# A change to a kernel

A Trainium2 kernel in raw Bass. Each change is traced through the code before it is run; then its result is given, and at the end why.

## The inputs

From the reference program:

~~~python
kernel_name = 'mk_prb_d1_jaxref_r8_7f3f34'
~~~

The reference program's inputs, by name, type and shape:

~~~text
L0_attn_X: float32 [8, 512, 128]
L0_attn_W_q: float32 [128, 128]
L0_attn_W_k: float32 [32, 128]
L0_attn_W_v: float32 [32, 128]
L0_attn_W_o: float32 [128, 128]
L0_ffn_centroids: float32 [8, 128]
L0_ffn_gamma: float32 [8, 128]
L0_ffn_beta: float32 [8, 128]
L0_ffn_W1: float32 [8, 512, 128]
L0_ffn_b1: float32 [8, 512]
L0_ffn_W2: float32 [8, 128, 512]
L0_ffn_b2: float32 [8, 128]
~~~

## The kernel

This version passes the check below. Parts that the changes do not touch are left out, as marked.

~~~python
from contextlib import ExitStack
import numpy as np
import concourse.bass as bass
from concourse import mybir
F32 = mybir.dt.float32
BF16 = mybir.dt.bfloat16
I32 = mybir.dt.int32
ALU = mybir.AluOpType
ACT = mybir.ActivationFunctionType
AX = mybir.AxisListType.X
P = 128
NB = 8
NI = 4
NK = NB * NI
S = 512
D = 128
NH = 16
NG = 4
E = 8
F = 512
EPS = 1e-5
SCALE = 1.0 / float(np.sqrt(np.float32(8)))
NT = (NK * P + E * (P - 1)) // P
ROW = 1168
C_W1, C_W2, C_G, C_B, C_B1, C_B2 = 0, 512, 1024, 1025, 1026, 1040
K_ID, K_MASK, K_TRI, K_ONE, K_COS, K_SIN = 0, 128, 256, 384, 512, 768
K_IE, K_IE8, K_J, K_T, K_P, K_Z, K_TOK = 1024, 1032, 1040, 1072, 1112, 1113, 1145
KW = 1177
XW = D + 2
NY = NK * P + NT * P
SPLIT = [(a, c) for a in range(3) for c in range(3)]
MROW = 96
class Flow:
    ENGINES = ("sync", "gpsimd", "scalar", "tensor", "vector")
    def __init__(self, nc, ctx):
        self.nc, self.ctx = nc, ctx
        self.queue = {e: [] for e in self.ENGINES}
        self.count, self.sems = {}, {}
        self.waited = {e: {} for e in self.ENGINES}
    def mark(self, sem, step):
        if sem not in self.sems:
            self.sems[sem] = self.ctx.enter_context(self.nc.semaphore(sem))
            self.count[sem] = 0
        self.count[sem] += step
        return sem, self.count[sem]
    def wait(self, eng, after):
        for m in after:
            if m is not None and self.waited[eng].get(m[0], 0) < m[1]:
                self.waited[eng][m[0]] = m[1]
                self.queue[eng].append(lambda e, s=self.sems[m[0]], v=m[1]: e.wait_ge(s, v))
    def do(self, eng, fn, after=(), sem=None, step=1):
        self.wait(eng, after)
        if sem is None:
            self.queue[eng].append(fn)
            return None
        m = self.mark(sem, step)
        self.queue[eng].append(lambda e, s=self.sems[sem]: fn(e).then_inc(s, step))
        return m
    def dma(self, eng, fn, after=(), sem=None):
        return self.do(eng, fn, after, sem, 16)
    def run(self, block):
        for name in self.ENGINES:
            def body(e, q=self.queue[name]):
                for f in q:
                    f(e)
            (block.sync if name == "sync" else block.gpsimd if name == "gpsimd" else block.scalar if name == "scalar"
             else block.tensor if name == "tensor" else block.vector)(body)
def build(nc, X_d, wq_d, wkv_d, wo_d, cen_d, tab_d, cst_d, out_d):
    with ExitStack() as ctx:
        fl = Flow(nc, ctx)
        do, dma = fl.do, fl.dma
        def sb(name, shape, dt=F32):
            return ctx.enter_context(nc.sbuf_tensor(name, shape, dt))
        def ps(name, shape, dt=F32):
            return ctx.enter_context(nc.psum_tensor(name, shape, dt))
        def dram(name, shape, dt=F32):
            return nc.dram_tensor(name, shape, dt, kind="Internal").ap()
        xs_d = dram("xs_d", (NT * P, XW))
        ys_d = dram("ys_d", (NY, D))
        qd = [dram(f"qd{b}", (P, 3, S), BF16) for b in range(NB)]
        kd = [dram(f"kd{b}", (32, 3, S), BF16) for b in range(NB)]
        cst = sb("cst", [P, KW])
        idf = cst[:, K_ID:K_ID + P]
        idb = sb("idb", [P, P], BF16)
        maskb = sb("maskb", [P, P], BF16)
        trib = sb("trib", [P, P], BF16)
        oneb = sb("oneb", [P, P], BF16)
        cosT = cst[:, K_COS:K_COS + 256].rearrange("p (i c) -> p i c", i=NI)
        sinT = cst[:, K_SIN:K_SIN + 256].rearrange("p (i c) -> p i c", i=NI)
        wq = sb("wq", [P, P])
        wkv = sb("wkv", [P, 64])
        wo = sb("wo", [P, P])
        cen = sb("cen", [P, E])
        X = sb("X", [P, NK, D])
        xn = sb("xn", [P, 2, NI, D])
        xh = sb("xh", [P, NK, XW])
        xr = sb("xr", [P, 2, NI, D])
        rt = sb("rt", [P, 2, NI, 64])
        xnT = sb("xnT", [P, S])
        xrT = sb("xrT", [P, S])
        qp = sb("qp", [P, 2, 3, S], BF16)
        kp = sb("kp", [32, 2, 3, S], BF16)
        qr = sb("qr", [P, S])
        kr = sb("kr", [32, S])
        Qop = sb("Qop", [P, 2, NH, S], BF16)
        Kop = sb("Kop", [P, 2, NG, S], BF16)
        V = sb("V", [P, NK, NG, 32])
        PT = [sb(f"PT{i}", [P, 4 * 1280]) for i in range(2)]
        st1, st2 = sb("st1", [P, NK, 6]), sb("st2", [P, NK, 6])
        mv1, mv2 = sb("mv1", [P, NK, 2]), sb("mv2", [P, NK, 2])
        rs1, rs2 = sb("rs1", [P, NK]), sb("rs2", [P, NK])
        mx = sb("mx", [P, 2, NI, 4])
        nm = sb("nm", [P, 2, NI, 2, 4], BF16)
        mT = sb("mT", [8, 2, S], BF16)
        O = sb("O", [P, 2, S])
# ... lines 116 to 133 left out
        posi = sb("posi", [P, NK], I32)
        widx = sb("widx", [P, NT], I32)
        MX = [ps(f"MX{i}", [P, 512]) for i in range(2)]
        SC = [ps(f"SC{i}", [P, 512]) for i in range(2)]
        PV = ps("PV", [P, 512])
        MI = [ps(f"MI{i}", [P, 512]) for i in range(3)]
        mi_n = [0]
        mi_free = [[], [], []]
        def misc():
            k = mi_n[0] % 3
            mi_n[0] += 1
            return k
        x_in = []
        for b in range(NB):
            x_in.append(dma("sync", lambda e, b=b: e.dma_start(
                X[:, NI * b:NI * b + NI, :], X_d[b].rearrange("(i p) d -> p i d", p=P)), sem=f"l_x{b}"))
            if b == 0:
                l_c = dma("sync", lambda e: e.dma_start(cst[:, :], cst_d), sem="l_cst")
                for t, s in ((cen, cen_d), (wq, wq_d), (wkv, wkv_d), (wo, wo_d)):
                    l_w = dma("sync", lambda e, t=t, s=s: e.dma_start(t[:, :], s), sem="l_w")
        consts = None
        for t, k in ((idb, K_ID), (maskb, K_MASK), (trib, K_TRI), (oneb, K_ONE)):
            consts = do("scalar", lambda e, t=t, k=k: e.activation(t[:, :], cst[:, k:k + P], ACT.Copy),
                        [l_c], "consts")
        do("gpsimd", lambda e: e.memset(Kop[:, :, :, :].bitcast(F32), 0.0), sem="clr")
        do("gpsimd", lambda e: e.memset(Qop[:, 0, :, :].bitcast(F32), 0.0), sem="clr")
        z_o = do("gpsimd", lambda e: e.memset(Qop[:, 1, :, :].bitcast(F32), 0.0), sem="clr")
        z_k = do("vector", lambda e: e.memset(Kop[MROW:MROW + 2, :, :, :], 1.0), [z_o], "v_one")
        z_v = do("gpsimd", lambda e: e.memset(V[:, :, :, :], 1.0), sem="clr")
        blank = PT[1][:, 0:NT * XW].rearrange("p (t d) -> p t d", t=NT)
        z = do("gpsimd", lambda e: e.memset(blank, 0.0), sem="clr")
        z = do("gpsimd", lambda e: e.tensor_scalar(
            blank[:, :, D], cst[:, K_T:K_T + NT], float(P), cst[:, K_P:K_P + 1], ALU.mult, ALU.add), [z, l_c], "clr")
        z = do("gpsimd", lambda e: e.tensor_scalar(blank[:, :, D], blank[:, :, D], float(NK * P), None, ALU.add),
               [z], "clr")
        zero_x = dma("sync", lambda e: e.dma_start(xs_d.rearrange("(t p) d -> p t d", p=P), blank), [z], "zx")
        z = do("gpsimd", lambda e: e.memset(xh[:, :, D + 1], 0.0), sem="clr")
        z_tok = do("gpsimd", lambda e: e.tensor_copy(xh[:, :, D], cst[:, K_TOK:K_TOK + NK]), sem="clr")
        st = {}
        def rstd(rs, mv, k0, after):
            r = rs[:, k0:k0 + NI]
            a = do("vector", lambda e: e.tensor_scalar(r, mv[:, k0:k0 + NI, 1], EPS, None, ALU.add), [after], "v_ln")
            a = do("scalar", lambda e: e.activation(r, r, ACT.Sqrt), [a], "a_ln")
            return do("vector", lambda e: e.reciprocal(r, r), [a], "v_ln")
        def norm(b):
            k0, u = NI * b, b % 2
            ks = range(k0, k0 + NI)
            for k in ks:
                a = do("vector", lambda e, k=k: e.bn_stats(st1[:, k, :], X[:, k, :]), [x_in[b]], "v_ln")
            for k in ks:
                a2 = do("vector", lambda e, k=k: e.bn_aggr(mv1[:, k, :], st1[:, k, :]), [a], "v_ln")
            a = rstd(rs1, mv1, k0, a2)
            for k in ks:
                a2 = do("vector", lambda e, k=k: e.tensor_scalar(
                    xn[:, u, k - k0, :], X[:, k, :], mv1[:, k, 0:1], rs1[:, k:k + 1], ALU.subtract, ALU.mult),
                    [a] + st.get(("xn", u), []), "v_ln")
            st["n", b] = a2
            for k in ks:
                a = do("vector", lambda e, k=k: e.bn_stats(st2[:, k, :], xn[:, u, k - k0, :]), [a2], "v_ln")
            for k in ks:
                a2 = do("vector", lambda e, k=k: e.bn_aggr(mv2[:, k, :], st2[:, k, :]), [a], "v_ln")
            a = rstd(rs2, mv2, k0, a2)
            for k in ks:
                st["h", b] = do("gpsimd", lambda e, k=k: e.tensor_scalar(
                    xh[:, k, 0:D], xn[:, u, k - k0, :], mv2[:, k, 0:1], rs2[:, k:k + 1], ALU.subtract, ALU.mult),
                    [a], "g_xh")
            st["xs", b] = do("gpsimd", lambda e: e.tensor_tensor(
                X[:, k0:k0 + NI, :], X[:, k0:k0 + NI, :], xn[:, u, :, :], ALU.add), [st["n", b]], "g_xs")
            m = misc()
            for i in range(NI):
                t = do("tensor", lambda e, i=i: e.transpose(MI[m][:, i * P:i * P + P], xn[:, u, i, :], idf),
                       [l_c, st["n", b]] + mi_free[m], "p_xnT")
            c = do("scalar", lambda e: e.activation(xnT[:, :], MI[m][:, :], ACT.Copy),
                   [t, st.get("xnT")], "a_xnT")
            mi_free[m] = [c]
            m2 = misc()
            for i in range(NI):
                t = do("tensor", lambda e, i=i: e.matmul(MI[m2][:, i * E:i * E + E], xnT[:, i * P:i * P + P],
                                                         cen[:, :], start=True, stop=True),
                       [c, l_w] + mi_free[m2], "p_sc")
            st["xnT"] = t
            r = do("vector", lambda e: e.tensor_copy(
                sc[:, k0:k0 + NI, :], MI[m2][:, 0:NI * E].rearrange("p (i c) -> p i c", i=NI)), [t], "v_sc")
            mi_free[m2] = [r]
            st["sc"] = r
        def rope(b, eng):
            u = b % 2
            v = xn[:, u, :, :].rearrange("p i (c two) -> p i c two", two=2)
            xe, xo = v[:, :, :, 0], v[:, :, :, 1]
            lo, hi = xr[:, u, :, 0:64], xr[:, u, :, 64:128]
            sem = "v_rope" if eng == "vector" else "g_rope"
            w = [st["n", b], l_c] + st.get(("xr", u), [])
            do(eng, lambda e: e.tensor_tensor(lo, xe, cosT, ALU.mult), w, sem)
            a = do(eng, lambda e: e.tensor_tensor(rt[:, u, :, :], xo, sinT, ALU.mult), w, sem)
            a = do(eng, lambda e: e.tensor_tensor(lo, lo, rt[:, u, :, :], ALU.subtract), [a], sem)
            do(eng, lambda e: e.tensor_tensor(hi, xe, sinT, ALU.mult), sem=sem)
            a = do(eng, lambda e: e.tensor_tensor(rt[:, u, :, :], xo, cosT, ALU.mult), [a], sem)
            a = do(eng, lambda e: e.tensor_tensor(hi, hi, rt[:, u, :, :], ALU.add), [a], sem)
            st["r", b] = a
            st["xn", u] = [a, st["h", b], st["xs", b]]
        def project(b):
            u, k0 = b % 2, NI * b
            m = misc()
            for i in range(NI):
                t = do("tensor", lambda e, i=i: e.transpose(MI[m][:, i * P:i * P + P], xr[:, u, i, :], idf),
                       [l_c, st["r", b]] + mi_free[m], "p_xrT")
            st["xr", u] = [t]
            c = do("scalar", lambda e: e.activation(xrT[:, :], MI[m][:, :], ACT.Copy),
                   [t, st.get("xrT")], "a_xrT")
            mi_free[m] = [c]
            mq, mk, mv = misc(), misc(), misc()
            tq = do("tensor", lambda e: e.matmul(MI[mq][:, :], wq[:, :], xrT[:, :], start=True, stop=True),
                    [c, l_w] + mi_free[mq], "p_q")
            tk = do("tensor", lambda e: e.matmul(MI[mk][0:32, :], wkv[:, 0:32], xrT[:, :], start=True, stop=True),
                    mi_free[mk], "p_q")
            for i in range(NI):
                tv = do("tensor", lambda e, i=i: e.matmul(MI[mv][:, i * 32:i * 32 + 32], xrT[:, i * P:i * P + P],
                                                          wkv[:, 32:64], start=True, stop=True), mi_free[mv], "p_q")
            st["xrT"] = tv
            ends = []
            for t, src, part, rem, n, key in ((tq, MI[mq], qp, qr, P, "q"), (tk, MI[mk], kp, kr, 32, "k")):
                w = [t, st.get((key, u))]
                a = do("scalar", lambda e, part=part, src=src, n=n: e.activation(
                    part[0:n, u, 0, :], src[0:n, :], ACT.Copy), w, "a_sp")
                v = do("vector", lambda e, part=part, src=src, n=n, rem=rem: e.tensor_tensor(
                    rem[0:n, :], src[0:n, :], part[0:n, u, 0, :], ALU.subtract), [a, st.get((key, "r"))], "v_sp")
                ends.append(v)
                a = do("scalar", lambda e, part=part, n=n, rem=rem: e.activation(
                    part[0:n, u, 1, :], rem[0:n, :], ACT.Copy), [v], "a_sp")
                v = do("vector", lambda e, part=part, n=n, rem=rem: e.tensor_tensor(
                    part[0:n, u, 2, :], rem[0:n, :], part[0:n, u, 1, :], ALU.subtract), [a], "v_sp")
                st[key, "r"] = v
                dst = qd[b] if key == "q" else kd[b]
                st[key, u] = dma("sync", lambda e, part=part, n=n, dst=dst: e.dma_start(dst, part[0:n, u, :, :]),
                                 [v], f"st_{key}{u}")
            mi_free[mq], mi_free[mk] = [ends[0]], [ends[1]]
            st["V", b] = do("vector", lambda e: e.tensor_copy(
                V[:, k0:k0 + NI, :, 0:8], MI[mv][:, 0:P].rearrange("p (i g d) -> p i g d", i=NI, g=NG)),
                [tv, z_v], "v_v")
            mi_free[mv] = [st["V", b]]
        def operands(b):
            u = b % 2
            free = [z_k] + [st.get(("scored", b - 2, g)) for g in range(NG)]
            for r, (a, c) in enumerate(SPLIT):
                dma("sync", lambda e, r=r, a=a: e.dma_start(
                    Qop[8 * r:8 * r + 8, u, :, :], qd[b][:, a, :].rearrange("(h d) t -> d h t", d=8)),
                    [st["q", u]] + free, f"ld_op{u}")
                st["op", b] = dma("sync", lambda e, r=r, c=c: e.dma_start(
                    Kop[8 * r:8 * r + 8, u, :, :], kd[b][:, c, :].rearrange("(g d) t -> d g t", d=8)),
                    [st["k", u]], f"ld_op{u}")
        def route():
            seq = lambda fn, after=(), eng="vector": do(eng, fn, list(after), "v_rt")
            bc = lambda a: a.unsqueeze(2).to_broadcast([P, NK, E])
            kc = lambda o, n: cst[:, o:o + n]
            a = seq(lambda e: e.tensor_reduce(smx[:, :], sc[:, :, :], AX, ALU.max), [st["sc"], l_c])
            x = do("scalar", lambda e: e.activation(ea[:, :], smx[:, :], ACT.Exp, scale=-1.0), [a], "a_al")
            a = seq(lambda e: e.tensor_tensor(eq[:, :, :], sc[:, :, :], bc(smx[:, :]), ALU.is_equal), [a])
# ... lines 291 to 319 left out
            a = seq(lambda e: e.tensor_tensor(incl[:, :, :], MI[m][:, 0:256].rearrange("p (k c) -> p k c", c=E),
                                              incl[:, :, :], ALU.add), [a])
            mi_free[m] = [a]
            a = seq(lambda e: e.tensor_tensor(incl[:, :, :], incl[:, :, :], oh[:, :, :], ALU.mult), [a])
            a = seq(lambda e: e.tensor_reduce(posf[:, :], incl[:, :, :], AX, ALU.add), [a])
            st["pos"] = seq(lambda e: e.tensor_copy(posi[:, :], posf[:, :]), [a])
            a = seq(lambda e: e.tensor_tensor(
                cmpt[:, :, :], kc(K_T, NT).unsqueeze(2).to_broadcast([P, NT, E]),
                tend[:, :].unsqueeze(1).to_broadcast([P, NT, E]), ALU.is_ge), [a3])
            a = seq(lambda e: e.tensor_reduce(et[:, :], cmpt[:, :, :], AX, ALU.add), [a])
            a = seq(lambda e: e.tensor_scalar(et[:, :], et[:, :], float(E - 1), float(P), ALU.min, ALU.mult), [a])
            a = seq(lambda e: e.tensor_scalar(et[:, :], et[:, :], kc(K_P, 1), None, ALU.add), [a])
            st["widx"] = seq(lambda e: e.tensor_copy(widx[:, :], et[:, :]), [a])
        def weights(t):
            st["wt", t] = dma("gpsimd", lambda e: e.indirect_dma_start(
                out=wt[t % 2][:, :], out_offset=None, in_=tab_d,
                in_offset=bass.IndirectOffsetOnAxis(ap=widx[:, t:t + 1], axis=0)),
                [st["widx"], st.get(("y", t - 2)), st.get(("hh", t - 2))], f"ld_wt{t % 2}")
        def scatter():
            for k in range(NK):
                st["scat"] = dma("gpsimd", lambda e, k=k: e.indirect_dma_start(
                    out=xs_d, out_offset=bass.IndirectOffsetOnAxis(ap=posi[:, k:k + 1], axis=0),
                    in_=xh[:, k, :], in_offset=None),
                    [st["pos"], zero_x, z_tok] + [st["h", b] for b in range(NB)], "scat")
        def load_tile(t):
            st["xt", t] = dma("sync", lambda e: e.dma_start(xt[t % 2][:, :], xs_d[t * P:t * P + P, :]),
                              [st["scat"], st.get(("xT", t - 2)), st.get(("tid", t - 2))], f"ld_xt{t % 2}")
        def ffn_in(t):
            m = misc()
            p = do("tensor", lambda e: e.transpose(MI[m][:, 0:P], xt[t % 2][:, 0:D], idf), [st["xt", t]] + mi_free[m],
                   "p_xT")
            st["xT", t] = p
            w = wt[t % 2]
            st["hT", t] = do("vector", lambda e: e.tensor_scalar(
                hT[:, t % 2, :], MI[m][:, 0:P], w[:, C_G:C_G + 1], w[:, C_B:C_B + 1], ALU.mult, ALU.add),
                [p, st["wt", t], st.get(("h", t - 2, "mm"))], "v_hT")
            mi_free[m] = [st["hT", t]]
            st["tid", t] = do("vector", lambda e: e.tensor_copy(tid[:, t % 2:t % 2 + 1], xt[t % 2][:, D:D + 1]),
                              [st.get(("yst", t - 2))], "v_tid")
        def ffn_up(t):
            m, w = misc(), wt[t % 2]
            for c in range(4):
                p = do("tensor", lambda e, c=c: e.matmul(
                    MI[m][:, c * P:c * P + P], w[:, C_W1 + c * P:C_W1 + c * P + P], hT[:, t % 2, :],
                    start=True, stop=True), [st["hT", t], st["wt", t]] + mi_free[m], "p_h")
            st["h", t, "mm"] = p
            for c in range(4):
                a = do("scalar", lambda e, c=c: e.activation(
                    h1[:, t % 2, c, :], MI[m][:, c * P:c * P + P], ACT.Relu, bias=w[:, C_B1 + c:C_B1 + c + 1]),
                    [p, st.get(("ymm", t - 2))], "a_h")
            mi_free[m] = [a]
            st["hh", t] = a
        def ffn_down(t):
            m, w = misc(), wt[t % 2]
            for c in range(4):
                p = do("tensor", lambda e, c=c: e.matmul(
                    MI[m][:, 0:D], h1[:, t % 2, c, :], w[:, C_W2 + c * P:C_W2 + c * P + P], start=(c == 0),
                    stop=(c == 3)), [st["hh", t]] + mi_free[m], "p_y")
            st["ymm", t] = p
            st["y", t] = a = do("vector", lambda e: e.tensor_tensor(
                yt[:, t % 2, :], MI[m][:, 0:D], w[:, C_B2:C_B2 + D], ALU.add), [p, st.get(("yst", t - 2))], "v_y")
            mi_free[m] = [a]
        def ffn_out(t):
            st["yst", t] = dma("gpsimd", lambda e: e.indirect_dma_start(
                out=ys_d, out_offset=bass.IndirectOffsetOnAxis(ap=tid[:, t % 2:t % 2 + 1], axis=0),
                in_=yt[:, t % 2, :], in_offset=None), [st["y", t], st["tid", t]], f"st_y{t % 2}")
            if t + 2 < NT:
                weights(t + 2)
                load_tile(t + 2)
        mxn, scn = [0], [0]
        mx_free, sc_free = [None, None], [None, None]
        def max_units(n):
            b, g = n // NG, n % NG
            u, q = b % 2, n % 2
            def unit(i, hs):
                def emit():
                    k = mxn[0] % 2
                    mxn[0] += 1
                    w = (i + 1) * P
                    for j, h in enumerate(hs):
                        do("tensor", lambda e, j=j, h=h: e.matmul(
                            MX[k][:, j * w:j * w + w], Qop[0:MROW, u, 4 * g + h, i * P:i * P + P],
                            Kop[0:MROW, u, g, 0:w], start=True, stop=False), [st["op", b], mx_free[k]])
                        t = do("tensor", lambda e, j=j: e.matmul(
                            MX[k][:, j * w + i * P:j * w + w], idb[:, :], maskb[:, :], start=False, stop=True),
                            [consts], sem="p_mx")
                    mx_free[k] = do("vector", lambda e: e.tensor_reduce(
                        mx[:, q, i, hs[0]:hs[0] + len(hs)],
                        MX[k][:, 0:w * len(hs)].rearrange("p (h t) -> p h t", t=w), AX, ALU.max),
                        [t, st.get(("nm", n - 2))], "v_mx")
                    st["mx", n] = mx_free[k]
                return emit
            return ([unit(3, [h]) for h in range(4)] + [unit(2, [h]) for h in range(4)]
                    + [unit(1, [0, 1]), unit(1, [2, 3]), unit(0, [0, 1, 2, 3])])
        def max_split(n):
            q = n % 2
            a = do("vector", lambda e: e.tensor_scalar(nm[:, q, :, 0, :], mx[:, q, :, :], -1.0, None, ALU.mult),
                   [st["mx", n], st.get(("mTp", n - 2))], "v_nm")
            st["nm", n] = do("vector", lambda e: e.scalar_tensor_tensor(
                out=nm[:, q, :, 1, :], in0=mx[:, q, :, :], scalar=-1.0, in1=nm[:, q, :, 0, :], op0=ALU.mult,
                op1=ALU.subtract), [a], "v_nm")
        def max_rows(n):
            b, g = n // NG, n % NG
            u, q, m = b % 2, n % 2, misc()
            pt = MI[m][:, :].bitcast(BF16)
            for i in range(NI):
                t = do("tensor", lambda e, i=i: e.transpose(
                    pt[0:8, i * P:i * P + P], nm[:, q, i, :, :].rearrange("p a h -> p (a h)"), idb[:, :]),
                    [st["nm", n]] + mi_free[m], "p_mT")
            st["mTp", n] = t
            a = do("scalar", lambda e: e.activation(mT[:, q, :], pt[0:8, 0:S], ACT.Copy), [t, st.get(("m", n - 2))], "a_mT")
            mi_free[m] = [a]
            for r in range(2):
                st["m", n] = dma("sync", lambda e, r=r: e.dma_start(
                    Qop[MROW + r:MROW + r + 1, u, 4 * g:4 * g + 4, :], mT[4 * r:4 * r + 4, q, :]),
                    [a, st.get(("scored", b - 2, g)), z_o], f"ld_m{q}")
        OFF = [0, 2048, 2048 + 1536, 2048 + 1536 + 1024]
        def score_units(n):
            b, g = n // NG, n % NG
            u, q = b % 2, n % 2
            def unit(j, hs, last):
                def emit():
                    k = scn[0] % 2
                    scn[0] += 1
                    w = S - j * P
                    o = OFF[j] + hs[0] * w
                    t = do("tensor", lambda e: e.matmul(
                        SC[k][:, 0:w * len(hs)].rearrange("p (h s) -> p h s", s=w),
                        Kop[:, u, g, j * P:j * P + P], Qop[:, u, 4 * g + hs[0]:4 * g + hs[0] + len(hs), j * P:S],
                        start=True, stop=True), [st["m", n], st["op", b], sc_free[k]], "p_sc2")
                    st["scored", b, g] = t
                    sc_free[k] = do("scalar", lambda e: e.activation(
                        PT[q][:, o:o + w * len(hs)], SC[k][:, 0:w * len(hs)], ACT.Exp, scale=SCALE),
                        [t, st.get(("pv", n - 2))], "a_ex")
                    if last:
                        blk = PT[q][:, OFF[j]:OFF[j] + 4 * w].rearrange("p (h s) -> p h s", s=w)[:, :, 0:P]
                        st["P", n, j] = do("gpsimd", lambda e: e.affine_select(
                            out=blk, in_=blk, compare_op=ALU.is_ge, fill=0.0, base=0,
                            pattern=[[0, 4], [1, P]], channel_multiplier=-1), [sc_free[k]], "g_mask")
                return emit
            return ([unit(0, [h], h == 3) for h in range(4)] + [unit(1, [h], h == 3) for h in range(4)]
                    + [unit(2, [0, 1], False), unit(2, [2, 3], True), unit(3, [0, 1, 2, 3], True)])
# ... lines 462 to 464 left out
            def unit(j):
                def emit():
                    w = S - j * P
                    for h in range(4):
                        t = do("tensor", lambda e, h=h: e.matmul(
                            PV[32 * h:32 * h + 32, j * P:S], V[:, NI * b + j, g, :],
                            PT[q][:, OFF[j] + h * w:OFF[j] + h * w + w], start=(j == 0), stop=(j == 3),
                            skip_group_check=True),
                            [st["P", n, j], st["V", b], st.get(("O", n - 1))], "p_pv")
                    st["pv", n] = t
                    if j == 3:
                        st["O", n] = do("scalar", lambda e: e.activation(O[:, q, :], PV[:, :], ACT.Copy),
                                        [t, st.get(("Ot", n - 2))], "a_O")
                return emit
# ... lines 479 to 493 left out
        def mix(b):
# ... lines 495 to 508 left out
            st["acc", b] = do("vector", lambda e: e.tensor_tensor(xv, MI[m2][:, :], xv, ALU.add),
                              [t, st["xs", b]], "v_acc")
            mi_free[m2] = [st["acc", b]]
        def load_y(b):
            st["yg", b] = dma("sync", lambda e: e.dma_start(
                xh[:, NI * b:NI * b + NI, 0:D], ys_d[b * S:b * S + S, :].rearrange("(i p) d -> p i d", p=P)),
                [st["yst", NT - 1], st["yst", NT - 2], st["scat"]], f"ld_yg{b}")
        def finish(b):
            for i in range(NI):
                k = NI * b + i
                a = do("vector", lambda e, k=k, i=i: e.scalar_tensor_tensor(
                    out=X[:, k, :], in0=xh[:, k, 0:D], scalar=alpha[:, k:k + 1], in1=X[:, k, :], op0=ALU.mult,
                    op1=ALU.add), [st["yg", b], st["alpha"], st["acc", b]], "v_fin")
            st["fin", b] = a
            st["out"] = dma("sync", lambda e: e.dma_start(
                out_d[b].rearrange("(i p) d -> p i d", p=P), X[:, NI * b:NI * b + NI, :]), [a], "st_out")
        NS = NB * NG
        norm(0)
        rope(0, "vector")
        project(0)
        operands(0)
        todo = []
        def first():
            weights(0)
            weights(1)
            load_tile(0)
            load_tile(1)
        for t in range(NT):
            todo += [lambda t=t: ffn_in(t), lambda t=t: ffn_up(t), lambda t=t: ffn_down(t), lambda t=t: ffn_out(t)]
        side = {}
        for b in range(1, NB):
            side[b - 1, 0] = [lambda b=b: norm(b)]
            side[b - 1, 3] = [lambda b=b: rope(b, "gpsimd")]
            side[b, 2] = [lambda b=b: project(b)]
        side[NB, 0] = [route]
        side[NB, 6] = [scatter, first]
        for b in range(1, NB):
            side.setdefault((max(4 * b - 2, 2), 8), []).append(lambda b=b: operands(b))
        FIRST, LAST = NB + 2, NS + 1
        per = len(todo) / (11 * (LAST - FIRST))
        owed = 0.0
        for r in range(NS + 5):
            mxu = max_units(r) if r < NS else []
            scu = score_units(r - 2) if 0 <= r - 2 < NS else []
            pvu = pv_units(r - 3) if 0 <= r - 3 < NS else []
            for s in range(11):
                if s == 1 and 0 <= r - 1 < NS:
                    max_rows(r - 1)
                if s < len(scu):
                    scu[s]()
                if s < len(mxu):
                    mxu[s]()
                if s % 3 == 0 and pvu:
                    pvu[s // 3]()
                if s == 2 and 0 <= r - 4 < NS:
                    heads(r - 4)
                if s == 5 and 0 <= r - 4 < NS and (r - 4) % NG == NG - 1:
# ... lines 566 to 587 left out
        for b in range(NB):
            if ("fin", b) not in st:
                finish(b)
        fl.wait("sync", [st["out"], st["yst", NT - 1], st["yst", NT - 2], st["scat"], zero_x,
                         st["q", 0], st["q", 1], st["k", 0], st["k", 1]])
        fl.run(ctx.enter_context(nc.Block()))
def kernel(**inputs):
    import concourse.bacc as bacc
    from concourse.bass_utils import run_bass_kernel_spmd
    a = {k[3:]: np.asarray(v) for k, v in inputs.items()}
    f32 = np.float32
    tab = np.zeros((E, P, ROW), f32)
    tab[:, :, C_W1:C_W1 + F] = a["ffn_W1"].transpose(0, 2, 1)
    tab[:, :, C_W2:C_W2 + F] = a["ffn_W2"].transpose(0, 2, 1).reshape(E, 4, P, D).transpose(0, 2, 1, 3).reshape(E, P, F)
    tab[:, :, C_G] = a["ffn_gamma"]
    tab[:, :, C_B] = a["ffn_beta"]
    tab[:, :, C_B1:C_B1 + 4] = a["ffn_b1"].reshape(E, 4, P).transpose(0, 2, 1)
    tab[:, :, C_B2:C_B2 + D] = a["ffn_b2"][:, None, :]
    cst = np.zeros((P, KW), f32)
    p = np.arange(P)
    cst[:, K_ID:K_ID + P] = np.eye(P)
    cst[:, K_MASK:K_MASK + P] = np.where(p[None, :] > p[:, None], -1e30, 0.0)
    cst[:, K_TRI:K_TRI + P] = p[:, None] < p[None, :]
    cst[:, K_ONE:K_ONE + P] = 1.0
    theta = (f32(1.0) / f32(10000.0) ** (np.arange(64, dtype=f32) / f32(64))).astype(f32)
    ang = np.arange(S, dtype=f32)[:, None] * theta[None, :]
    for k, fn in ((K_COS, np.cos), (K_SIN, np.sin)):
        cst[:, k:k + 256] = fn(ang).astype(f32).reshape(NI, P, 64).transpose(1, 0, 2).reshape(P, 256)
    cst[:, K_IE:K_IE + E] = np.arange(E)
    cst[:, K_IE8:K_IE8 + E] = np.arange(E) + 8
    cst[:, K_J:K_J + 32] = np.arange(32) * P
    cst[:, K_T:K_T + NT] = np.arange(NT)
    cst[:, K_P] = p
    cst[:, K_TOK:K_TOK + NK] = np.arange(NK)[None, :] * P + p[:, None]
    arrays = {
        "X": a["attn_X"],
# ... lines 624 to 632 left out
    args = [nc.dram_tensor(k, v.shape, mybir.dt.from_np(v.dtype), kind="ExternalInput").ap() for k, v in arrays.items()]
    out = nc.dram_tensor("out", (NB, S, D), F32, kind="ExternalOutput").ap()
# ... lines 635 to 638 left out
~~~

## The check

Each version is built for the chip and then run in the instruction-level simulator with its race detector on. The run must end, and the outputs must be finite and agree with the reference within bounds. A version can fail by a data race, a semaphore race, a deadlock, NaN or inf, wrong values, a read of memory that it has not written, or a refusal by the build. The simulator fills memory that was never written with NaN and refuses most reads of bytes that still belong to an earlier tile.

## Change 1, to the kernel above

~~~diff
--- before.py
+++ after.py
@@ -23,9 +23,9 @@
 NT = (NK * P + E * (P - 1)) // P
 ROW = 1168
 C_W1, C_W2, C_G, C_B, C_B1, C_B2 = 0, 512, 1024, 1025, 1026, 1040
-K_ID, K_MASK, K_TRI, K_ONE, K_COS, K_SIN = 0, 128, 256, 384, 512, 768
+K_ID, K_TRI, K_ONE, K_COS, K_SIN, K_MASK = 0, 128, 256, 512, 768, 1177
 K_IE, K_IE8, K_J, K_T, K_P, K_Z, K_TOK = 1024, 1032, 1040, 1072, 1112, 1113, 1145
-KW = 1177
+KW = 1177 + 512
 XW = D + 2
 NY = NK * P + NT * P
 SPLIT = [(a, c) for a in range(3) for c in range(3)]
@@ -82,7 +82,6 @@
         cst = sb("cst", [P, KW])
         idf = cst[:, K_ID:K_ID + P]
         idb = sb("idb", [P, P], BF16)
-        maskb = sb("maskb", [P, P], BF16)
         trib = sb("trib", [P, P], BF16)
         oneb = sb("oneb", [P, P], BF16)
         cosT = cst[:, K_COS:K_COS + 256].rearrange("p (i c) -> p i c", i=NI)
@@ -92,7 +91,6 @@
         wo = sb("wo", [P, P])
         cen = sb("cen", [P, E])
         X = sb("X", [P, NK, D])
-        xn = sb("xn", [P, 2, NI, D])
         xh = sb("xh", [P, NK, XW])
         xr = sb("xr", [P, 2, NI, D])
         rt = sb("rt", [P, 2, NI, 64])
@@ -152,14 +150,16 @@
                 for t, s in ((cen, cen_d), (wq, wq_d), (wkv, wkv_d), (wo, wo_d)):
                     l_w = dma("sync", lambda e, t=t, s=s: e.dma_start(t[:, :], s), sem="l_w")
         consts = None
-        for t, k in ((idb, K_ID), (maskb, K_MASK), (trib, K_TRI), (oneb, K_ONE)):
+        for t, k in ((idb, K_ID), (trib, K_TRI), (oneb, K_ONE)):
             consts = do("scalar", lambda e, t=t, k=k: e.activation(t[:, :], cst[:, k:k + P], ACT.Copy),
                         [l_c], "consts")
-        do("gpsimd", lambda e: e.memset(Kop[:, :, :, :].bitcast(F32), 0.0), sem="clr")
-        do("gpsimd", lambda e: e.memset(Qop[:, 0, :, :].bitcast(F32), 0.0), sem="clr")
-        z_o = do("gpsimd", lambda e: e.memset(Qop[:, 1, :, :].bitcast(F32), 0.0), sem="clr")
-        z_k = do("vector", lambda e: e.memset(Kop[MROW:MROW + 2, :, :, :], 1.0), [z_o], "v_one")
-        z_v = do("gpsimd", lambda e: e.memset(V[:, :, :, :], 1.0), sem="clr")
+        z_v0 = do("gpsimd", lambda e: e.memset(V[:, 0:NI, :, :], 1.0), sem="clr")
+        z_k, z_q = [], []
+        for u in range(2):
+            z = do("gpsimd", lambda e, u=u: e.memset(Kop[:, u, :, :].bitcast(F32), 0.0), sem="clr")
+            z_k.append(do("gpsimd", lambda e, u=u: e.memset(Kop[MROW:MROW + 2, u, :, :], 1.0), [z], "clr"))
+            z_q.append(do("gpsimd", lambda e, u=u: e.memset(Qop[:, u, :, :].bitcast(F32), 0.0), [z_k[u]], "clr"))
+        z_v = do("gpsimd", lambda e: e.memset(V[:, NI:NK, :, :], 1.0), sem="clr")
         blank = PT[1][:, 0:NT * XW].rearrange("p (t d) -> p t d", t=NT)
         z = do("gpsimd", lambda e: e.memset(blank, 0.0), sem="clr")
         z = do("gpsimd", lambda e: e.tensor_scalar(
@@ -167,50 +167,63 @@
         z = do("gpsimd", lambda e: e.tensor_scalar(blank[:, :, D], blank[:, :, D], float(NK * P), None, ALU.add),
                [z], "clr")
         zero_x = dma("sync", lambda e: e.dma_start(xs_d.rearrange("(t p) d -> p t d", p=P), blank), [z], "zx")
-        z = do("gpsimd", lambda e: e.memset(xh[:, :, D + 1], 0.0), sem="clr")
+        do("gpsimd", lambda e: e.memset(xh[:, :, D + 1], 0.0), sem="clr")
         z_tok = do("gpsimd", lambda e: e.tensor_copy(xh[:, :, D], cst[:, K_TOK:K_TOK + NK]), sem="clr")
         st = {}
-        def rstd(rs, mv, k0, after):
-            r = rs[:, k0:k0 + NI]
-            a = do("vector", lambda e: e.tensor_scalar(r, mv[:, k0:k0 + NI, 1], EPS, None, ALU.add), [after], "v_ln")
+        def stats(which, b0, b1):
+            dst, mv = (st1, mv1) if which == 1 else (st2, mv2)
+            ks = range(NI * b0, NI * b1)
+            for k in ks:
+                src = X[:, k, :] if which == 1 else xh[:, k, 0:D]
+                a = do("vector", lambda e, k=k, src=src: e.bn_stats(dst[:, k, :], src),
+                       [x_in[k // NI] if which == 1 else st["n", k // NI]], "v_ln")
+            for k in ks:
+                a2 = do("vector", lambda e, k=k: e.bn_aggr(mv[:, k, :], dst[:, k, :]), [a], "v_ln")
+            if which == 1:
+                invert(1, b0, b1, a2)
+            st["mv", which] = a2
+        def invert(which, b0, b1, after):
+            mv, rs = (mv1, rs1) if which == 1 else (mv2, rs2)
+            r = rs[:, NI * b0:NI * b1]
+            a = do("vector", lambda e: e.tensor_scalar(r, mv[:, NI * b0:NI * b1, 1], EPS, None, ALU.add), [after],
+                   "v_ln")
             a = do("scalar", lambda e: e.activation(r, r, ACT.Sqrt), [a], "a_ln")
-            return do("vector", lambda e: e.reciprocal(r, r), [a], "v_ln")
+            a = do("vector", lambda e: e.reciprocal(r, r), [a], "v_ln")
+            for b in range(b0, b1):
+                st["rs", which, b] = a
+        def stats2(b):
+            stats(2, b, b + 1)
+        def rstd2():
+            invert(2, 0, NB, st["mv", 2])
         def norm(b):
-            k0, u = NI * b, b % 2
-            ks = range(k0, k0 + NI)
-            for k in ks:
-                a = do("vector", lambda e, k=k: e.bn_stats(st1[:, k, :], X[:, k, :]), [x_in[b]], "v_ln")
-            for k in ks:
-                a2 = do("vector", lambda e, k=k: e.bn_aggr(mv1[:, k, :], st1[:, k, :]), [a], "v_ln")
-            a = rstd(rs1, mv1, k0, a2)
-            for k in ks:
-                a2 = do("vector", lambda e, k=k: e.tensor_scalar(
-                    xn[:, u, k - k0, :], X[:, k, :], mv1[:, k, 0:1], rs1[:, k:k + 1], ALU.subtract, ALU.mult),
-                    [a] + st.get(("xn", u), []), "v_ln")
-            st["n", b] = a2
-            for k in ks:
-                a = do("vector", lambda e, k=k: e.bn_stats(st2[:, k, :], xn[:, u, k - k0, :]), [a2], "v_ln")
-            for k in ks:
-                a2 = do("vector", lambda e, k=k: e.bn_aggr(mv2[:, k, :], st2[:, k, :]), [a], "v_ln")
-            a = rstd(rs2, mv2, k0, a2)
-            for k in ks:
-                st["h", b] = do("gpsimd", lambda e, k=k: e.tensor_scalar(
-                    xh[:, k, 0:D], xn[:, u, k - k0, :], mv2[:, k, 0:1], rs2[:, k:k + 1], ALU.subtract, ALU.mult),
-                    [a], "g_xh")
+            for k in range(NI * b, NI * b + NI):
+                st["n", b] = do("vector", lambda e, k=k: e.tensor_scalar(
+                    xh[:, k, 0:D], X[:, k, :], mv1[:, k, 0:1], rs1[:, k:k + 1], ALU.subtract, ALU.mult),
+                    [st["rs", 1, b]], "v_ln")
+        def residual(b):
+            k0 = NI * b
             st["xs", b] = do("gpsimd", lambda e: e.tensor_tensor(
-                X[:, k0:k0 + NI, :], X[:, k0:k0 + NI, :], xn[:, u, :, :], ALU.add), [st["n", b]], "g_xs")
-            m = misc()
-            for i in range(NI):
-                t = do("tensor", lambda e, i=i: e.transpose(MI[m][:, i * P:i * P + P], xn[:, u, i, :], idf),
+                X[:, k0:k0 + NI, :], X[:, k0:k0 + NI, :], xh[:, k0:k0 + NI, 0:D], ALU.add), [st["n", b]], "g_xs")
+        def renorm(b):
+            for k in range(NI * b, NI * b + NI):
+                st["h", b] = do("vector", lambda e, k=k: e.tensor_scalar(
+                    xh[:, k, 0:D], xh[:, k, 0:D], mv2[:, k, 0:1], rs2[:, k:k + 1], ALU.subtract, ALU.mult),
+                    [st["rs", 2, b], st["r", b], st["xs", b], st["xnTp", b]], "v_xh")
+        def router_in(b):
+            k0, m = NI * b, misc()
+            for i in range(NI):
+                t = do("tensor", lambda e, i=i: e.transpose(MI[m][:, i * P:i * P + P], xh[:, k0 + i, 0:D], idf),
                        [l_c, st["n", b]] + mi_free[m], "p_xnT")
-            c = do("scalar", lambda e: e.activation(xnT[:, :], MI[m][:, :], ACT.Copy),
-                   [t, st.get("xnT")], "a_xnT")
-            mi_free[m] = [c]
-            m2 = misc()
+            st["xnTp", b] = t
+            st["xnTc"] = do("scalar", lambda e: e.activation(xnT[:, :], MI[m][:, :], ACT.Copy),
+                            [t, st.get("xnT")], "a_xnT")
+            mi_free[m] = [st["xnTc"]]
+        def router(b):
+            k0, m2 = NI * b, misc()
             for i in range(NI):
                 t = do("tensor", lambda e, i=i: e.matmul(MI[m2][:, i * E:i * E + E], xnT[:, i * P:i * P + P],
                                                          cen[:, :], start=True, stop=True),
-                       [c, l_w] + mi_free[m2], "p_sc")
+                       [st["xnTc"], l_w] + mi_free[m2], "p_sc")
             st["xnT"] = t
             r = do("vector", lambda e: e.tensor_copy(
                 sc[:, k0:k0 + NI, :], MI[m2][:, 0:NI * E].rearrange("p (i c) -> p i c", i=NI)), [t], "v_sc")
@@ -218,7 +231,7 @@
             st["sc"] = r
         def rope(b, eng):
             u = b % 2
-            v = xn[:, u, :, :].rearrange("p i (c two) -> p i c two", two=2)
+            v = xh[:, NI * b:NI * b + NI, 0:D].rearrange("p i (c two) -> p i c two", two=2)
             xe, xo = v[:, :, :, 0], v[:, :, :, 1]
             lo, hi = xr[:, u, :, 0:64], xr[:, u, :, 64:128]
             sem = "v_rope" if eng == "vector" else "g_rope"
@@ -230,17 +243,18 @@
             a = do(eng, lambda e: e.tensor_tensor(rt[:, u, :, :], xo, cosT, ALU.mult), [a], sem)
             a = do(eng, lambda e: e.tensor_tensor(hi, hi, rt[:, u, :, :], ALU.add), [a], sem)
             st["r", b] = a
-            st["xn", u] = [a, st["h", b], st["xs", b]]
-        def project(b):
-            u, k0 = b % 2, NI * b
+        def project_in(b):
+            u = b % 2
             m = misc()
             for i in range(NI):
                 t = do("tensor", lambda e, i=i: e.transpose(MI[m][:, i * P:i * P + P], xr[:, u, i, :], idf),
                        [l_c, st["r", b]] + mi_free[m], "p_xrT")
             st["xr", u] = [t]
-            c = do("scalar", lambda e: e.activation(xrT[:, :], MI[m][:, :], ACT.Copy),
-                   [t, st.get("xrT")], "a_xrT")
-            mi_free[m] = [c]
+            st["xrTc"] = do("scalar", lambda e: e.activation(xrT[:, :], MI[m][:, :], ACT.Copy),
+                            [t, st.get("xrT")], "a_xrT")
+            mi_free[m] = [st["xrTc"]]
+        def project(b):
+            u, k0, c = b % 2, NI * b, st["xrTc"]
             mq, mk, mv = misc(), misc(), misc()
             tq = do("tensor", lambda e: e.matmul(MI[mq][:, :], wq[:, :], xrT[:, :], start=True, stop=True),
                     [c, l_w] + mi_free[mq], "p_q")
@@ -269,11 +283,11 @@
             mi_free[mq], mi_free[mk] = [ends[0]], [ends[1]]
             st["V", b] = do("vector", lambda e: e.tensor_copy(
                 V[:, k0:k0 + NI, :, 0:8], MI[mv][:, 0:P].rearrange("p (i g d) -> p i g d", i=NI, g=NG)),
-                [tv, z_v], "v_v")
+                [tv, z_v0 if b == 0 else z_v], "v_v")
             mi_free[mv] = [st["V", b]]
         def operands(b):
             u = b % 2
-            free = [z_k] + [st.get(("scored", b - 2, g)) for g in range(NG)]
+            free = [z_k[u], z_q[u]] + [st.get(("scored", b - 2, g)) for g in range(NG)]
             for r, (a, c) in enumerate(SPLIT):
                 dma("sync", lambda e, r=r, a=a: e.dma_start(
                     Qop[8 * r:8 * r + 8, u, :, :], qd[b][:, a, :].rearrange("(h d) t -> d h t", d=8)),
@@ -335,12 +349,11 @@
                 out=wt[t % 2][:, :], out_offset=None, in_=tab_d,
                 in_offset=bass.IndirectOffsetOnAxis(ap=widx[:, t:t + 1], axis=0)),
                 [st["widx"], st.get(("y", t - 2)), st.get(("hh", t - 2))], f"ld_wt{t % 2}")
-        def scatter():
-            for k in range(NK):
-                st["scat"] = dma("gpsimd", lambda e, k=k: e.indirect_dma_start(
-                    out=xs_d, out_offset=bass.IndirectOffsetOnAxis(ap=posi[:, k:k + 1], axis=0),
-                    in_=xh[:, k, :], in_offset=None),
-                    [st["pos"], zero_x, z_tok] + [st["h", b] for b in range(NB)], "scat")
+        def scatter(k):
+            st["scat"] = dma("gpsimd", lambda e: e.indirect_dma_start(
+                out=xs_d, out_offset=bass.IndirectOffsetOnAxis(ap=posi[:, k:k + 1], axis=0),
+                in_=xh[:, k, :], in_offset=None),
+                [st["pos"], zero_x, z_tok, st["h", k // NI]], "scat")
         def load_tile(t):
             st["xt", t] = dma("sync", lambda e: e.dma_start(xt[t % 2][:, :], xs_d[t * P:t * P + P, :]),
                               [st["scat"], st.get(("xT", t - 2)), st.get(("tid", t - 2))], f"ld_xt{t % 2}")
@@ -397,17 +410,14 @@
                     mxn[0] += 1
                     w = (i + 1) * P
                     for j, h in enumerate(hs):
-                        do("tensor", lambda e, j=j, h=h: e.matmul(
+                        t = do("tensor", lambda e, j=j, h=h: e.matmul(
                             MX[k][:, j * w:j * w + w], Qop[0:MROW, u, 4 * g + h, i * P:i * P + P],
-                            Kop[0:MROW, u, g, 0:w], start=True, stop=False), [st["op", b], mx_free[k]])
-                        t = do("tensor", lambda e, j=j: e.matmul(
-                            MX[k][:, j * w + i * P:j * w + w], idb[:, :], maskb[:, :], start=False, stop=True),
-                            [consts], sem="p_mx")
-                    mx_free[k] = do("vector", lambda e: e.tensor_reduce(
-                        mx[:, q, i, hs[0]:hs[0] + len(hs)],
-                        MX[k][:, 0:w * len(hs)].rearrange("p (h t) -> p h t", t=w), AX, ALU.max),
-                        [t, st.get(("nm", n - 2))], "v_mx")
-                    st["mx", n] = mx_free[k]
+                            Kop[0:MROW, u, g, 0:w], start=True, stop=True), [st["op", b], mx_free[k]], "p_mx")
+                    for j, h in enumerate(hs):
+                        a = do("vector", lambda e, j=j, h=h: e.tensor_tensor_reduce(
+                            MX[k][:, j * w:j * w + w], MX[k][:, j * w:j * w + w], cst[:, K_MASK + S - w:K_MASK + S], 1.0, -3e38,
+                            ALU.add, ALU.max, mx[:, q, i, h:h + 1]), [t, st.get(("nm", n - 2))], "v_mx")
+                    mx_free[k] = st["mx", n] = a
                 return emit
             return ([unit(3, [h]) for h in range(4)] + [unit(2, [h]) for h in range(4)]
                     + [unit(1, [0, 1]), unit(1, [2, 3]), unit(0, [0, 1, 2, 3])])
@@ -432,7 +442,7 @@
             for r in range(2):
                 st["m", n] = dma("sync", lambda e, r=r: e.dma_start(
                     Qop[MROW + r:MROW + r + 1, u, 4 * g:4 * g + 4, :], mT[4 * r:4 * r + 4, q, :]),
-                    [a, st.get(("scored", b - 2, g)), z_o], f"ld_m{q}")
+                    [a, st.get(("scored", b - 2, g)), z_q[u]], f"ld_m{q}")
         OFF = [0, 2048, 2048 + 1536, 2048 + 1536 + 1024]
         def score_units(n):
             b, g = n // NG, n % NG
@@ -523,10 +533,21 @@
             st["out"] = dma("sync", lambda e: e.dma_start(
                 out_d[b].rearrange("(i p) d -> p i d", p=P), X[:, NI * b:NI * b + NI, :]), [a], "st_out")
         NS = NB * NG
+        stats(1, 0, 1)
         norm(0)
         rope(0, "vector")
+        residual(0)
+        project_in(0)
         project(0)
         operands(0)
+        stats(1, 1, NB)
+        norm(1)
+        rope(1, "gpsimd")
+        residual(1)
+        router_in(0)
+        router(0)
+        for b in range(2, NB):
+            norm(b)
         todo = []
         def first():
             weights(0)
@@ -536,15 +557,28 @@
         for t in range(NT):
             todo += [lambda t=t: ffn_in(t), lambda t=t: ffn_up(t), lambda t=t: ffn_down(t), lambda t=t: ffn_out(t)]
         side = {}
+        def at(r, s, fn, *a):
+            side.setdefault((r, s), []).append(lambda: fn(*a))
+        for b in range(NB):
+            at(0, b + 2, stats2, b)
         for b in range(1, NB):
-            side[b - 1, 0] = [lambda b=b: norm(b)]
-            side[b - 1, 3] = [lambda b=b: rope(b, "gpsimd")]
-            side[b, 2] = [lambda b=b: project(b)]
-        side[NB, 0] = [route]
-        side[NB, 6] = [scatter, first]
+            if b > 1:
+                at(b - 2, 1, rope, b, "gpsimd")
+                at(b - 2, 1, residual, b)
+            at(b - 1, 3, router_in, b)
+            at(b - 1, 6, router, b)
+            at(b - 1, 4, project_in, b)
+            at(b - 1, 8, project, b)
+            at(b, 9, renorm, b)
+        at(1, 1, rstd2)
+        at(1, 9, renorm, 0)
+        at(NB, 2, route)
+        for k in range(NK):
+            at(NB + (4 + k // 2) // 11, (4 + k // 2) % 11, scatter, k)
+        at(NB + 2, 0, first)
         for b in range(1, NB):
             side.setdefault((max(4 * b - 2, 2), 8), []).append(lambda b=b: operands(b))
-        FIRST, LAST = NB + 2, NS + 1
+        FIRST, LAST = NB + 2, NS + 2
         per = len(todo) / (11 * (LAST - FIRST))
         owed = 0.0
         for r in range(NS + 5):
@@ -606,7 +640,7 @@
     cst = np.zeros((P, KW), f32)
     p = np.arange(P)
     cst[:, K_ID:K_ID + P] = np.eye(P)
-    cst[:, K_MASK:K_MASK + P] = np.where(p[None, :] > p[:, None], -1e30, 0.0)
+    cst[:, K_MASK + S - P:K_MASK + S] = np.where(p[None, :] > p[:, None], -1e30, 0.0)
     cst[:, K_TRI:K_TRI + P] = p[:, None] < p[None, :]
     cst[:, K_ONE:K_ONE + P] = 1.0
     theta = (f32(1.0) / f32(10000.0) ** (np.arange(64, dtype=f32) / f32(64))).astype(f32)
~~~

### Trace

1. The diff, in order.
   - Constants: `K_MASK` moves to 1177, `K_TRI` and `K_ONE` to 128 and 256, and `KW` becomes 1689.
   - `maskb` and `xn` go. `xh[:, k, 0:D]` now carries the first normalised X.
   - Clears: `V` splits into `z_v0`/`z_v`, and `Kop`/`Qop` are cleared per `u` with `z_k[u]`, `z_q[u]`. The memset of ones moves to gpsimd. All use `clr`.
   - `norm` splits into `stats`, `invert`, `norm`, `residual`, `renorm`, `router_in` and `router`. `project` splits into `project_in` and `project`.
   - `scatter` takes one `k`.
   - Max units lose the mask matmul and use `tensor_tensor_reduce` in place on `MX[k]`, with accumulator `mx`.
   - The schedule moves, and `LAST = NS + 2`. The host fills the mask at `K_MASK + S - P`.

2. Constant layout. `K_TOK` ends at 1145 + 32 = 1177, where the mask area begins; the area ends at 1689 = `KW`. The host writes the triangle at 1561..1689 and leaves 1177..1561 zero. For i=3, w=512, the slice is 1177..1689: 384 zeros, then the triangle on the diagonal block. For i=0, w=128, the slice is 1561..1689. Both match the old mask position `i * P:w`. Per partition, `cst` grows 2048 bytes while `xn` frees 4096 and `maskb` 256, so space shrinks.

3. Clears. gpsimd emits V0, then K0 zeros, K0 ones waiting for the zeros, Q0 waiting for the ones, the same for u=1, then the rest of V. Only gpsimd increments `clr`, so each threshold has one meaning. `operands(b)` waits `[z_k[u], z_q[u]]` on sync before both its Qop and Kop DMAs, since the Kop DMA follows on that queue. `max_rows` waits `z_q[u]`. `V[:, 0:4]` is covered by `z_v0` for b=0, and later blocks wait `z_v`. Rows 72..95 stay zero and Kop rows 96, 97 hold ones before any score matmul through `st["op", b]`.

4. Are the reads after `norm` ordered? `stats(1, 0, 1)` gives `st["rs", 1, 0]`, and `norm(0)` waits for it. `stats(1, 1, NB)` has all aggregates wait the last `bn_stats`, then one rsqrt chain serves blocks 1..7. `rope`, `residual`, `router_in` and `stats2` all wait `st["n", b]`. `residual` overwrites X only after that mark, and X's vector readers precede it on `v_ln`.

5. Does `renorm` overwrite `xh` under a reader? Its waits are `[st["rs", 2, b], st["r", b], st["xs", b], st["xnTp", b]]`: the statistics, rope, residual and PE transpose readers. `stats2(b)` is emitted at (0, b+2), so all eight precede `rstd2` at (1, 1). For b=0 and 1 renorm is at (1, 9). For b=7: rope and residual at (5, 1), router_in at (6, 3), renorm at (7, 9). Every key exists by then, and all four readers are named.

6. Columns D and D+1 of `xh` are written by gpsimd while vector may write `0:D`. Those are different bytes, 512..519 of each 520-byte row against 0..511. An exact detector has no overlap here. Scatter waits `z_tok`, whose count also covers the D+1 memset.

7. Single buffers. `xrT`: project_in(b) at (b-1, 4), project(b) at (b-1, 8), project_in(b+1) at (b, 4), whose copy waits `st["xrT"]`. `xnT`: router_in(1) at (0, 3) waits router(0)'s matmuls, and router(1) at (0, 6) reads it. `xr[0]` and `rt[0]`: rope(2) at (0, 1) waits project_in(0)'s transposes, which waited rope(0). Rope(7) at (5, 1) waits project_in(5) from (4, 4). The MI bank picks record their release before another call, and project's three consecutive picks are distinct.

8. Does running project earlier disturb `operands`? At (2, 8) the list runs project(3), then operands(1). `st["q", 1]` is now project(3)'s mark, threshold 32 on `st_q1`. That over-waits but includes project(1)'s DMA. Project(3) waits 16 before rewriting `qp[1]`, so its own DMA cannot supply that 16. `qd[b]` and `kd[b]` are per block. A wait always names an already emitted mark, so the queues cannot form a cycle.

9. The max unit. All matmuls of a unit come first, each start and stop, in disjoint columns of one bank. A later `start` clears bits but leaves the data, and nothing accumulates afterwards. Every vector op waits the last `p_mx`, so PE and DVE do not share the bank at once. The next matmul in `MX[k]` waits the last vector op. Operands: one PSUM input and one SBUF input, fp32 output to PSUM; the Trainium skill's PSUM page permits one PSUM tensor input on VectorE and 4-byte writes. Adding 0 or -1e30 and taking the maximum from -3e38 gives the former maximum. Vector already waited `l_c` in `rope(0, "vector")`, so the mask is loaded. The Trainium skill does not give this builder call's argument order; the positional order is plausible as written.

10. The removed mask matmul also carried tensor's `[consts]` wait. Does `max_rows` still read a written `idb`? Its transposes wait `nm` and `mi_free`. Tensor earlier waits `a_xrT` in `project(0)`, from a ScalarE activation queued behind all four constant copies. The Trainium skill's TensorE page calls ScalarE strict FIFO, and that increment fires on completion, so the copies are finished. `trib` and `oneb` in route come later behind the same wait. The order is indirect yet real; a detector refusing to infer completion across semaphores would object. The old unit already relied on such inference for its first matmul, which had no semaphore, on TensorE only.

11. Route and scatter. router(7) is at (6, 6), route at (8, 2). Scatter k=0 is at (8, 4), k=13 at (8, 10), k=31 at (9, 8). `first` at (10, 0) sees the final `scat` mark. Each scatter waits its own block's `h`, `pos` and `zero_x`. FFN pacing: 156 / (11·24) = 0.59 per step, so a threshold of one would issue nothing at (10, 0) before `first`. The popping loop and the calls to `load_y` are left out, so the effect of `LAST = 34` there is not visible. The left-out parts of heads, kernel, mix, pv_units and route are not judged either.

12. Weighing. No printed path shows an unordered overlap, a wrong index or an illegal memory. The riskiest new access is the PE read of `idb` without `consts`, closed by project(0)'s `[c, l_w] + mi_free[mq]` wait on a later ScalarE completion. Remaining doubts are the detector's view of that order and the unseen tail of the schedule. The forecast is a pass, with a data race as the next candidate.

Verdict before the run: it passes the check (chance of passing: 77 in 100).

### Result

The version passed the check.

## Why change 1 passed

A near version failed with a data race:

~~~text
RaceCondition: Single-core race (core 0)
WRITE(junk) without proper synchronization with prior op WRITE(junk) which is DVE instruction #113, but this WRITE is only synchronized with DVE instructions through #83.
Prior Instruction I-6227 : DVE TENSOR_TENSOR_REDUCE_ADD_MAX wait:S[p_mx]>=1 out=[dt.bfloat16@junk_set:[[512, 128], [1, 512]], dt.float32@mx_set+12:[[32, 128], [1, 1]]] in=[dt.float32@MX0_set:[[512, 128], [1, 512]], dt.float32@cst_set+1177:[[1689, 128], [1, 512]], -300000000000000000000000000000000000000, 1] isa_opcode=174 verify=True op_name=TENSOR_TENSOR_REDUCE_ADD_MAX rd1_en=True subdim=0 shape=CustomDveShape.TTSS imm2=0.0 row=1 perf_max=0 stateful=False 
[cut]
~~~

From that version to this one:

~~~diff
--- before.py
+++ after.py
@@ -83,5 +83,4 @@
         idf = cst[:, K_ID:K_ID + P]
         idb = sb("idb", [P, P], BF16)
-        junk = sb("junk", [P, S], BF16)
         trib = sb("trib", [P, P], BF16)
         oneb = sb("oneb", [P, P], BF16)
@@ -417,5 +416,5 @@
                     for j, h in enumerate(hs):
                         a = do("vector", lambda e, j=j, h=h: e.tensor_tensor_reduce(
-                            junk[:, 0:w], MX[k][:, j * w:j * w + w], cst[:, K_MASK + S - w:K_MASK + S], 1.0, -3e38,
+                            MX[k][:, j * w:j * w + w], MX[k][:, j * w:j * w + w], cst[:, K_MASK + S - w:K_MASK + S], 1.0, -3e38,
                             ALU.add, ALU.max, mx[:, q, i, h:h + 1]), [t, st.get(("nm", n - 2))], "v_mx")
                     mx_free[k] = st["mx", n] = a
~~~

The easiest break was the mandatory elementwise output of `tensor_tensor_reduce`, which nobody reads. This version sends it to `MX[k][:, j * w:j * w + w]`, over its own input.

Within a unit each head `j` has its own columns, so consecutive vector writes are disjoint. Across units `k` alternates. A later unit's matmul on the same bank waits `mx_free[k]`, the previous vector mark, and its vector ops wait `t` on `p_mx`. The bank's rewrites are therefore ordered through TensorE. The one-column outputs `mx[:, q, i, h:h + 1]` are distinct, and reuse waits `nm` of `n - 2`.

The near version wrote `junk[:, 0:w]` from every op. The message names instruction #113, reading `MX0` with w=512 and writing `mx_set+12`, hence i=3, h=0. A later `junk` write was synchronized with DVE only through #83. It is likely the next unit's op on `MX1`, whose `t` carries no wait for the previous unit; the second instruction is cut off.

The deciding rule, from the message: two DVE writes to the same bytes need a wait or an explicit drain between them, despite one queue. The Trainium skill's Vector engine page measures same-engine read-after-write without a semaphore as unsafe, but does not state this write-after-write case. Chip harm from the unread `junk` is not run.

The trace in hindsight. The forecast was right. Step 9 decided it: "The next matmul in `MX[k]` waits the last vector op" is the line that orders the in-place writes. It applied disjoint columns only to the matmuls and never asked whether consecutive vector outputs overlap, the near version's fault.

Step 10 is false in "queued behind all four constant copies". The changed loop has three: `idb`, `trib`, `oneb`. Its ordering argument survives.

The result settles step 10's doubt about the detector inferring completion through `a_xrT`, and step 9's about the argument order. Step 11's "threshold of one" is a guess at left-out lines, and it says the loop is unseen.

To carry over. When an instruction gains a throwaway elementwise output, check whether consecutive ops on that engine write the same bytes, and find the wait that orders each rewrite; one queue did not satisfy the race detector here.
